# A change to a kernel

A Trainium2 kernel in raw Bass. Each change is traced through the code before it is run; then its result is given, and at the end why.

## The inputs

From the reference program:

~~~python
kernel_name = 'mk_perceiver_d2_seqx_r8_82b5a5'
~~~

The reference program's inputs, by name, type and shape:

~~~text
x: float32 [2, 128, 128]
ctx_1024: float32 [2, 2048, 128]
fside_BxSxS2_0: float32 [2, 128, 2048]
mask_1xSxS2_if1: int32 [1, 128, 2048]
mask_BxSxS2_ik1: int32 [2, 128, 2048]
L0_xattn_Wq: float32 [128, 128]
L0_xattn_bq: float32 [128]
L0_xattn_Wk: float32 [128, 128]
L0_xattn_bk: float32 [128]
L0_xattn_Wv: float32 [128, 128]
L0_xattn_bv: float32 [128]
L0_xattn_Wo: float32 [128, 128]
L0_xattn_bo: float32 [128]
L0_attn_W_write: float32 [128, 128]
L0_attn_W_read: float32 [128, 128]
L0_attn_decay: float32 []
L0_attn_log_alpha: float32 []
L0_ffn_w_gate: float32 [8, 128]
L0_ffn_w_fc: float32 [8, 64, 128]
L0_ffn_w_proj: float32 [8, 128, 64]
L1_xattn_wq_k: float32 [128, 128]
L1_xattn_wq_b: float32 [128]
L1_xattn_wk_k: float32 [128, 128]
L1_xattn_wk_b: float32 [128]
L1_xattn_wv_k: float32 [128, 128]
L1_xattn_wv_b: float32 [128]
L1_xattn_wo_k: float32 [128, 128]
L1_xattn_wo_b: float32 [128]
L1_attn_W_qkv: float32 [384, 128]
L1_attn_b_qkv: float32 [384]
L1_ffn_norm_g: float32 [128]
L1_ffn_norm_b: float32 [128]
L1_ffn_slot_g: float32 [128]
L1_ffn_slot_b: float32 [128]
L1_ffn_scale: float32 [1]
L1_ffn_slot_embeds: float32 [16, 64, 128]
L1_ffn_Wg: float32 [16, 128, 256]
L1_ffn_bg: float32 [16, 256]
L1_ffn_Wu: float32 [16, 128, 256]
L1_ffn_bu: float32 [16, 256]
L1_ffn_Wd: float32 [16, 256, 128]
L1_ffn_bd: float32 [16, 128]
~~~

## The kernel

This version passes the check below. Parts that the changes do not touch are left out, as marked.

~~~python
from contextlib import ExitStack
import concourse.bass as bass
from concourse import mybir
ALU = mybir.AluOpType
ACT = mybir.ActivationFunctionType
AX_X = mybir.AxisListType.X
F32 = mybir.dt.float32
BF16 = mybir.dt.bfloat16
I32 = mybir.dt.int32
B, N, D, T = 2, 128, 128, 2048
C = T // 128
HALF = T // 2
HEADS, DH = 16, 8
PARTS = 3
ROWS = PARTS * PARTS * DH
E0, I0 = 8, 64
E1, SLOTS, F1 = 16, 64, 256
# ... lines 18 to 22 left out
ITEMS = B * HEADS
# ... lines 24 to 30 stand in the diff
THIRD = (("wq1", 128), ("wo1", 128), ("wo1_b_rows", 128), ("wqkv_t", 384), ("bv_rows", 128), ("future", 128),
# ... lines 32 to 38 stand in the diff
mask1_ready s0_psum s0_masked s0_args s0_exp pt0_psum pt0_ready o0_psum o0_ready y0_psum x_ready
# ... lines 40 to 43 left out
scores_psum scores_masked exp_ready pt_psum pt_copied pg_dve pg_pool pv_psum heads_copied heads_psum
# ... lines 45 to 51 stand in the diff
    views, at = {}, 0
    for name, n in names:
        views[name] = packed[:, at:at + n]
        at += n
    return views
def build(nc, a, out, k_dram, q_dram):
    with ExitStack() as ctx:
        def sb(name, shape, dt=F32):
# ... lines 60 to 69 stand in the diff
        ctx_t = sb("ctx_t", [128, B, T])
# ... lines 71 to 73 left out
        k_parts = sb("k_parts", [128, PARTS, B, T], BF16)
        keys = sb("keys", [ROWS, RING, T], BF16)
        queries = sb("queries", [ROWS, HEADS, B * N], BF16)
        v = sb("v", [128, B, C, D])
        lg = sb("lg", [128, 2, T])
# ... lines 79 to 84 stand in the diff
        wg = ctx_t[:, :, :].rearrange("p b t -> p (b t)").rearrange("p (e f) -> p e f", e=E1)
# ... lines 86 to 91 left out
        xn = sb("xn", [128, B, D])
# ... lines 93 to 99 left out
        t0 = sb("t0", [128, B * N])
# ... lines 101 to 107 stand in the diff
        rowc = cols[:, 16:18]
        bqbk = cols[:, 18:19]
        alpha, lgam, e1col = cols[:, 19:20], cols[:, 20:21], cols[:, 21:22]
# ... lines 111 to 117 stand in the diff
        router = sb("router", [128, 8, B * E0])
        versus = sb("versus", [128, 3, B * E0 * E0])
        ps = ctx.enter_context(nc.psum_tensor("ps", [128, 8, 512], F32))
        def wide(slot):
            return ps[:, 2 * slot:2 * slot + 2, :].rearrange("p a n -> p (a n)")
        combine = lg[:, 0, :].rearrange("p (e b n) -> p e b n", e=E1, b=B)
        combine_t = lg[:, 1, :].rearrange("p (e n) -> p e n", e=E1)
        dispatch_t = pg[:, 0, :].rearrange("p (k n) -> p k n", k=16)
        dispatch = pg[:, 1, :].rearrange("p (b n) -> p b n", b=B)
        slots_t = mask1[:, 0, :].rearrange("p (e b n) -> p e b n", e=E1, b=B)
# ... lines 128 to 134 left out
        xt2 = xnt[:, :, 1:N + 1]
# ... lines 136 to 170 stand in the diff
            sp.dma_start(wu, a["wu"]).then_inc(s["wu_in"], 16)
            sp.dma_start(wd, a["wd"]).then_inc(s["wd_in"], 16)
            sp.dma_start(bd, a["bd"]).then_inc(s["bd_in"], 16)
            for i in range(RING, ITEMS):
                sp.wait_ge(s["scores_psum"], 2 * (i - RING) + 2)
                load_keys(i)
            sp.wait_ge(s["out_ready"], 2)
            sp.dma_start(out.rearrange("b n d -> n b d"), x[4]).then_inc(s["out_saved"], 16)
            sp.wait_ge(s["out_saved"], 16)
        @block.gpsimd
        def _(pool):
            chain = [0]
            def link(ins):
                chain[0] += 1
                ins.then_inc(s["pool_chain"], 1)
                pool.wait_ge(s["pool_chain"], chain[0])
            def inverse_root(k, n=B):
                pool.wait_ge(s["var_ready"], k + 1)
                pool.tensor_tensor(rstd[:, 0:n], ve[:, 0:n], minus_half[:, 0:n], ALU.pow).then_inc(s["rstd_ready"], 1)
# ... lines 190 to 193 left out
            def split(kb):
                b, half = kb // 2, kb % 2
                part = [k_parts[:, p, b, half * HALF:(half + 1) * HALF] for p in range(PARTS)]
                rest = k_full[:, kb % 2, :]
                pool.wait_ge(s["kp_copied"], kb + 1)
                link(pool.tensor_tensor(rest, rest, part[0], ALU.subtract))
# ... lines 200 to 215 stand in the diff
                    pool.wait_ge(s["pt_copied"], 2 * i + n + 1)
                    if n == 0 and i >= 2:
                        pool.wait_ge(s["pv_psum"], i - 1)
                    g = g_t[:, i // HEADS].rearrange("p c n -> p (c n)")[:, q * 512:(q + 1) * 512]
                    pool.tensor_tensor(pg[:, i % 2, q * 512:(q + 1) * 512], pc[:, n, :], g, ALU.mult)\
                        .then_inc(s["pg_pool"], 1)
# ... lines 222 to 224 left out
        def _(act):
            act.wait_ge(s["first_in"], 16)
            act.activation(e1col, w["decay"], ACT.Exp, scale=-1.0).then_inc(s["decay_exp"], 1)
            act.activation(alpha, w["log_alpha"], ACT.Exp).then_inc(s["decay_exp"], 1)
# ... lines 229 to 241 stand in the diff
                if kb >= 2:
                    act.wait_ge(s["k_parts"], kb - 1)
                act.activation(k_full[:, kb % 2, :], wide(kb % 2), ACT.Identity, bias=w["wk1_b"])
                act.activation(k_parts[:, 0, b, half * HALF:(half + 1) * HALF], wide(kb % 2), ACT.Identity,
                               bias=w["wk1_b"]).then_inc(s["kp_copied"], 1)
            act.wait_ge(s["logits_max"], 1)
            act.activation(router[:, 2, :], router[:, 1, :], ACT.Exp).then_inc(s["router_exp"], 1)
            act.wait_ge(s["h0_psum"], 1)
# ... lines 250 to 291 stand in the diff
                    act.wait_ge(s["hmid_ready"], 2 * (e - 1))
                for k in range(2):
                    act.activation(gate_h[:, e % 2, k, :], ps[:, 4 + e % 2, k * 128:(k + 1) * 128], ACT.Gelu,
                                   bias=w["bg"][:, 2 * e + k:2 * e + k + 1]).then_inc(s["gate_ready"], 1)
        @block.vector
        def _(dve):
            chain = [0]
            def link(ins):
                chain[0] += 1
                ins.then_inc(s["dve_chain"], 1)
                dve.wait_ge(s["dve_chain"], chain[0])
            norms = [0]
            def normalise(xin, xout, k, n=B):
                for b in range(n):
                    link(dve.bn_stats(stats[:, b, :], xin[:, b, :]))
                    link(dve.bn_aggr(mv[:, b, :], stats[:, b, :]))
                dve.tensor_scalar(ve[:, 0:n], mv[:, 0:n, 1:2].rearrange("p b o -> p (b o)"), EPS, None, ALU.add)\
                   .then_inc(s["var_ready"], 1)
                dve.wait_ge(s["rstd_ready"], k + 1)
                for b in range(n):
                    ins = dve.tensor_scalar(xout[:, b, :], xin[:, b, :], mv[:, b, 0:1], rstd[:, b:b + 1],
                                            ALU.subtract, ALU.mult)
                    if n == B:
                        ins.then_inc(s["xn_ready"], 1)
                    else:
                        ins.then_inc(s["se_ready"], 1)
# ... lines 318 to 327 stand in the diff
            keep_transpose(0)
            dve.wait_ge(s["decay_exp"], 1)
            dve.tensor_scalar(e1col, e1col, 1.0, None, ALU.add).then_inc(s["decay_one"], 1)
# ... lines 331 to 336 left out
            link(dve.tensor_tensor(xb[:, :, :], x[0], w["bo_rows"].unsqueeze(1).to_broadcast([128, B, D]), ALU.add))
# ... lines 338 to 355 left out
                dve.tensor_tensor(bias0[:, o], m0c[:, o], f, ALU.mult).then_inc(s["s0_args"], 1)
# ... lines 357 to 373 left out
            def keep_values(vb):
                b, half = vb // 2, vb % 2
                dve.wait_ge(s["vp_psum"], vb + 1)
                dve.tensor_tensor(v[:, b, half * 8:half * 8 + 8, :], wide(vb % 2).rearrange("p (c d) -> p c d", c=8),
                                  w["wv1_b_rows"].unsqueeze(1).to_broadcast([128, 8, D]), ALU.add)\
                   .then_inc(s["v_ready"], 1)
            dve.wait_ge(s["v0_psum"], 1)
            dve.tensor_copy(t0[:, :], ps[:, 7, 0:256]).then_inc(s["v0_ready"], 1)
# ... lines 382 to 403 stand in the diff
                return t.rearrange("p (b e) -> p b e", b=B)
# ... lines 405 to 409 left out
            dve.tensor_tensor(by_batch(shifted), by_batch(l), over_rest(top), ALU.subtract).then_inc(s["logits_max"], 1)
# ... lines 411 to 420 left out
            link(dve.scalar_tensor_tensor(out=wts, in0=rank, scalar=1.5, in1=ex, op0=ALU.is_lt, op1=ALU.mult))
# ... lines 422 to 438 stand in the diff
            link(dve.tensor_scalar(t0[:, :], ps[:, 5, 0:256], w["wq1_b"], -S1_SCALE, ALU.add, ALU.mult))
            link(dve.tensor_copy(q_split[:, 0, :], t0[:, :]))
# ... lines 441 to 446 stand in the diff
                   .then_inc(s["set_ready"], 1)
# ... lines 448 to 460 stand in the diff
            def by_group(i, n):
                q = 2 * n
                dve.wait_ge(s["pt_psum"], 4 * i + q + 1)
                if n == 0 and i >= 2:
                    dve.wait_ge(s["pv_psum"], i - 1)
# ... lines 466 to 482 stand in the diff
            dve.wait_ge(s["wo_psum"], 1)
# ... lines 484 to 488 left out
            dve.tensor_scalar(t0[:, :], ps[:, 7, 0:256], w["bq_self"], -S0_SCALE, ALU.add, ALU.mult).then_inc(s["q2_ready"], 1)
            dve.wait_ge(s["v2_psum"], 1)
            dve.tensor_tensor(t2[:, :].rearrange("p (b n) -> p b n", b=B), ps[:, 3, 0:256].rearrange("p (b n) -> p b n", b=B),
                              w["bv_rows"].unsqueeze(1).to_broadcast([128, B, D]), ALU.add).then_inc(s["v2_ready"], 1)
            dve.wait_ge(s["cs_psum"], 1)
            for b in range(B):
                dve.tensor_tensor_reduce(lg[:, 0, b * N:(b + 1) * N], ps[:, 4, b * N:(b + 1) * N], w["future"], 1.0, FAR,
                                         ALU.add, ALU.min, m2[:, b:b + 1]).then_inc(s["cs_masked"], 1)
# ... lines 497 to 505 left out
            dve.tensor_scalar(t0[:, :], ps[:, 6, 0:256], w["norm_g"], w["norm_b"], ALU.mult, ALU.add).then_inc(s["xft_ready"], 1)
# ... lines 507 to 532 stand in the diff
                    dve.wait_ge(s["y_psum"], e - 1)
                dve.tensor_tensor(eo[:, e % 2, :], ps[:, 2 + e % 2, 0:128], bd[:, e, :], ALU.add).then_inc(s["eo_ready"], 1)
            dve.wait_ge(s["bd_in"], 16)
# ... lines 536 to 552 left out
        def _(pe):
            mm, tp = pe.matmul, pe.transpose
# ... lines 555 to 585 left out
            def project_keys(kb):
                b, half = kb // 2, kb % 2
                if kb < 2:
                    pe.wait_ge(s["s0_masked"], 3 + kb)
                else:
                    pe.wait_ge(s["kp_copied"], kb - 1)
                for n in range(2):
                    ins = mm(ps[:, 2 * half + n, :], w["wk1"],
                             ctx_t[:, b, half * HALF + n * 512:half * HALF + (n + 1) * 512], start=True, stop=True)
                ins.then_inc(s["kp_psum"], 1)
            def project_values(vb):
                b, half = vb // 2, vb % 2
                if vb < 2:
                    pe.wait_ge(s["kp_copied"], 3 + vb)
                else:
                    pe.wait_ge(s["v_ready"], vb - 1)
                for c in range(8):
                    t = (half * 8 + c) * 128
                    ins = mm(ps[:, 2 * half + c // 4, (c % 4) * 128:(c % 4 + 1) * 128], ctx_t[:, b, t:t + 128], w["wv1"],
                             start=True, stop=True)
# ... lines 606 to 612 stand in the diff
                for q in range(4):
# ... lines 614 to 616 left out
                    for n in range(4):
# ... lines 618 to 625 stand in the diff
                    ins = mm(ps[:, 6, b * N:(b + 1) * N], ctx_r[:, b, c, :], pg[:, b, c * 128:(c + 1) * 128],
                             start=(c == 0), stop=(c == C - 1))
                ins.then_inc(s["o0_psum"], 1)
# ... lines 629 to 635 stand in the diff
                ins = mm(ps[:, 7, b * N:(b + 1) * N], xt(b), w["ww_t"], start=True, stop=True)
            ins.then_inc(s["v0_psum"], 1)
# ... lines 638 to 655 stand in the diff
                ins = mm(ps[:, 7, b * E0:(b + 1) * E0], xt(b), w["wgate_t"], start=True, stop=True)
            ins.then_inc(s["rl_psum"], 1)
# ... lines 658 to 664 stand in the diff
                    at = b * 512 + k * 128
# ... lines 666 to 673 left out
            transpose_rows(3, 6)
# ... lines 675 to 689 stand in the diff
                    at = half * HALF + n * 512
                    ins = mm(ps[:, 2 * half + n, :], queries[:, h, b * N:(b + 1) * N], keys[:, i % RING, at:at + 512],
# ... lines 692 to 747 stand in the diff
            ins.then_inc(s["att_psum"], 1)
# ... lines 749 to 754 left out
            mm(ps[:, 7, 0:256], w["wqkv_t"][:, 0:128], xt2, start=True, stop=True).then_inc(s["q2_psum"], 1)
            mm(ps[:, 5, 0:256], w["wqkv_t"][:, 128:256], xt2, start=True, stop=True).then_inc(s["k2_psum"], 1)
# ... lines 757 to 774 left out
            pe.wait_ge(s["xft_ready"], 1)
# ... lines 776 to 802 stand in the diff
                    pe.wait_ge(s["gate_ready"], 2 * (e - 1))
# ... lines 804 to 838 left out
def kernel(**inputs):
# ... lines 840 to 843 left out
    def rows(vector):
# ... lines 845 to 850 stand in the diff
    select = np.zeros((128, 4, DH), f)
# ... lines 852 to 855 left out
    qkv_b = i["L1_attn_b_qkv"]
    parts = {
# ... lines 858 to 865 left out
# ... lines 866 to 882 stand in the diff
# ... lines 883 to 892 left out
    for name, array in arrays.items():
# ... lines 894 to 900 stand in the diff
    return r.results[0]["out_0"]
~~~

## The check

Each version is built for the chip and then run in the instruction-level simulator with its race detector on. The run must end, and the outputs must be finite and agree with the reference within bounds. A version can fail by a data race, a semaphore race, a deadlock, NaN or inf, wrong values, a read of memory that it has not written, or a refusal by the build. The simulator fills memory that was never written with NaN and refuses most reads of bytes that still belong to an earlier tile.

## Change 1, to the kernel above

~~~diff
--- before.py
+++ after.py
@@ -24,7 +24,8 @@
 RING = 4
 S0_SCALE = float(D) ** -0.5
 S1_SCALE = float(DH) ** -0.5
-FIRST = (("ident", 128), ("x", B * D), ("wq_t", 128), ("wk_t", 128), ("wv_t", 128), ("wo", 128), ("bo_rows", 128),
+START = (("ident", 128), ("x", B * D))
+FIRST = (("wq_t", 128), ("wk_t", 128), ("wv_t", 128), ("wo", 128), ("bo_rows", 128),
          ("bq", 1), ("bk", 1), ("bv", 1), ("decay", 1), ("log_alpha", 1), ("wk1_b", 1))
 SECOND = (("wk1", 128), ("wv1", 128), ("wv1_b_rows", 128), ("steps", 128), ("causal", 128), ("ww_t", 128), ("wr_t", 128),
           ("wgate_t", E0), ("lower", E0 * E0), ("wfc_t", E0 * I0), ("wproj_t", E0 * I0))
@@ -32,7 +33,7 @@
          ("select", 4 * DH), ("norm_g_rows", 128), ("norm_b_rows", 128), ("bg", 2 * E1), ("bu", 2 * E1),
          ("wq1_b", 1), ("bq_self", 1), ("bk_self", 1), ("norm_g", 1), ("norm_b", 1), ("slot_g", 1), ("slot_b", 1), ("scale", 1))
 SIGNALS = """
-first_in second_in third_in ctxt_in0 ctxt_in1 ctxr_in mask0_in mask1_in g_in slots_in wg_in wu_in wd_in bd_in
+start_in first_in second_in third_in ctxt_in0 ctxt_in1 ctxr_in mask0_in mask1_in g_in slots_in wg_in wu_in wd_in bd_in
 ones_set dve_chain pool_chain
 var_ready rstd_ready xn_ready xnt_psum xnt_ready
 fold_src fold_psum fold_ready qp_psum qp_ready row_psum xb_ready
@@ -45,7 +46,7 @@
 at_ready att_psum att_ready wo_psum
 q2_psum k2_psum v2_psum q2_ready k2_ready v2_ready cs_psum cs_masked cs_exp pst_psum pst_ready ys_psum
 se_rstd se_ready se_psum set_ready xf_ready xft_ready
-ln_psum ln_max combine_exp ls_psum ls_shift dispatch_exp dispatch_ready dt_psum dt_dve dt_act ct_psum ct_dve ct_act
+ln_psum ln_max combine_exp ls_psum ls_max dispatch_exp dispatch_ready dt_psum dt_dve ct_psum ct_dve ct_act
 sl_psum sl_dve sl_act g_psum u_psum gate_ready hmid_ready eo_psum eo_ready y_psum out_ready out_saved
 """.split()
 def columns(packed, names):
@@ -60,10 +61,11 @@
             return ctx.enter_context(nc.sbuf_tensor(name, shape, dt))
         s = {name: ctx.enter_context(nc.semaphore(name)) for name in SIGNALS}
         keys_in = [s[f"keys_in{i}"] for i in range(RING)]
+        start = sb("start", [128, sum(n for _, n in START)])
         first = sb("first", [128, sum(n for _, n in FIRST)])
-        second = sb("second", [128, sum(n for _, n in SECOND)])
+        second = sb("second", [128, T])
         third = sb("third", [128, sum(n for _, n in THIRD)])
-        w = {**columns(first, FIRST), **columns(second, SECOND), **columns(third, THIRD)}
+        w = {**columns(start, START), **columns(first, FIRST), **columns(second, SECOND), **columns(third, THIRD)}
         ident = w["ident"]
         ones = sb("ones", [128, 128])
         minus_half = sb("minus_half", [128, 8])
@@ -79,6 +81,7 @@
         pg = sb("pg", [128, 2, T])
         pc = sb("pc", [128, 2, 512])
         se_t = sb("se_t", [128, NS])
+        ring = [lg[:, 0, :], lg[:, 1, :], second[:, :]]
         mask0 = g_t[:, 1].rearrange("p c n -> p (c n)")
         k_full = g_t[:, 0].rearrange("p (u c) n -> p u (c n)", u=2)
         se = pc[:, :, :].rearrange("p a (k d) -> p (a k) d", d=D)
@@ -101,7 +104,7 @@
         t1 = sb("t1", [128, B * N])
         t2 = sb("t2", [128, B * N])
         q_split = sb("q_split", [128, PARTS, B * N], BF16)
-        heads_sb = sb("heads_sb", [128, 512])
+        heads_sb = sb("heads_sb", [128, 256])
         cols = sb("cols", [128, 96])
         m0 = cols[:, 0:4]
         flag, nflag, bias0, m0c, den0, rinv0 = (cols[:, 4 + 2 * i:6 + 2 * i] for i in range(6))
@@ -111,7 +114,7 @@
         m2, den2, rinv2 = cols[:, 22:24], cols[:, 24:26], cols[:, 26:28]
         m_c, den_c, rinv_c = cols[:, 28:30], cols[:, 30:32], cols[:, 32:34]
         sg, sbias = cols[:, 34:35], cols[:, 35:36]
-        mn = cols[:, 36:40]
+        mn = cols[:, 72:78]
         d_max, d_sum = cols[:, 40:56], cols[:, 56:72]
         den1 = sb("den1", [128, ITEMS])
         rinv1 = sb("rinv1", [128, ITEMS])
@@ -136,35 +139,36 @@
         block = ctx.enter_context(nc.Block())
         @block.sync
         def _(sp):
+            sp.dma_start(start[:, :], a["start"]).then_inc(s["start_in"], 16)
             sp.dma_start(first[:, :], a["first"]).then_inc(s["first_in"], 16)
             sp.dma_start(ctx_t[:, 0, :], a["ctx_t"][:, 0, :]).then_inc(s["ctxt_in0"], 16)
             sp.dma_start(mask0.bitcast(I32), a["mask0"]).then_inc(s["mask0_in"], 16)
             sp.dma_start(ctx_t[:, 1, :], a["ctx_t"][:, 1, :]).then_inc(s["ctxt_in1"], 16)
-            sp.dma_start(second[:, :], a["second"]).then_inc(s["second_in"], 16)
+            sp.dma_start(second[:, 0:sum(n for _, n in SECOND)], a["second"]).then_inc(s["second_in"], 16)
             sp.dma_start(ctx_r[:, :, :, :], a["ctx_r"]).then_inc(s["ctxr_in"], 16)
             sp.dma_start(se, a["slots"]).then_inc(s["slots_in"], 16)
             sp.dma_start(third[:, :], a["third"]).then_inc(s["third_in"], 16)
             sp.dma_start(mask1[:, :, :].bitcast(I32), a["mask1"]).then_inc(s["mask1_in"], 16)
             for b in range(B):
                 sp.wait_ge(s["k_parts"], 2 * b + 2)
-                sp.dma_start(k_dram[b].rearrange("a r t -> r a t"), k_parts[:, :, b, :]).then_inc(s["k_saved"], 16)
+                for p in range(PARTS):
+                    sp.dma_start(k_dram[b, :, p], k_parts[:, p, b, :]).then_inc(s["k_saved"], 16)
             sp.wait_ge(s["s0_masked"], 4)
             sp.dma_start(g_t[:, :, :, :], a["g_t"]).then_inc(s["g_in"], 16)
             def load_keys(i):
                 b, h = i // HEADS, i % HEADS
-                for r in range(PARTS):
-                    sp.dma_start(keys[24 * r:24 * r + 24, i % RING, :], k_dram[b, :, DH * h:DH * h + DH, :])\
-                      .then_inc(keys_in[i % RING], 16)
-            sp.wait_ge(s["k_saved"], 32)
+                sp.dma_start(keys[:, i % RING, :], k_dram[b, h].rearrange("p d t -> (p d) t").unsqueeze(0)
+                             .to_broadcast([PARTS, PARTS * DH, T])).then_inc(keys_in[i % RING], 16)
+            sp.wait_ge(s["k_saved"], 16 * B * PARTS)
             for i in range(RING):
                 load_keys(i)
             sp.wait_ge(s["q_parts"], 1)
-            sp.dma_start(q_dram.rearrange("a r n -> r a n"), q_split[:, :, :]).then_inc(s["q_saved"], 16)
+            sp.dma_start(q_dram.rearrange("r p n -> p r n"), q_split[:, :, :]).then_inc(s["q_saved"], 16)
             sp.wait_ge(s["q_saved"], 16)
             for r in range(PARTS):
-                for p in range(PARTS):
-                    sp.dma_start(queries[24 * r + 8 * p:24 * r + 8 * p + 8, :, :],
-                                 q_dram[r].rearrange("(h d) n -> d h n", d=DH)).then_inc(s["queries_in"], 16)
+                sp.dma_start(queries[24 * r:24 * r + 24, :, :],
+                             q_dram[r].rearrange("(d h) n -> d (h n)", d=DH).unsqueeze(0)
+                             .to_broadcast([PARTS, DH, HEADS * B * N])).then_inc(s["queries_in"], 16)
             sp.wait_ge(s["vp_psum"], 4)
             sp.dma_start(wg, a["wg"]).then_inc(s["wg_in"], 16)
             sp.wait_ge(s["o0_psum"], 2)
@@ -200,16 +204,16 @@
                 link(pool.tensor_scalar(part[1], rest, 1.0, 0.0, ALU.mult, ALU.add))
                 pool.tensor_tensor(part[2], rest, part[1], ALU.subtract).then_inc(s["k_parts"], 1)
             split(0)
+            inverse_root(1)
             split(1)
-            inverse_root(1)
+            inverse_root(2)
             split(2)
-            inverse_root(2, 8)
-            split(3)
-            inverse_root(3)
-            inverse_root(4)
             pool.wait_ge(s["mask1_in"], 16)
             pool.tensor_scalar(mask1[:, :, :], mask1[:, :, :].bitcast(I32), -MASKED, MASKED, ALU.mult, ALU.add)\
                 .then_inc(s["mask1_ready"], 1)
+            inverse_root(3)
+            split(3)
+            inverse_root(4, 8)
             pool.wait_ge(s["g_in"], 16)
             for i in range(ITEMS):
                 for n, q in enumerate((1, 3)):
@@ -229,13 +233,13 @@
             act.wait_ge(s["decay_one"], 1)
             act.activation(lgam, e1col, ACT.Ln).then_inc(s["decay_log"], 1)
             act.wait_ge(s["decay_log"], 1)
+            for b in range(B):
+                act.wait_ge(s["s0_args"], b + 1)
+                act.activation(lg[:, b, :], lg[:, b, :], ACT.Exp, bias=bias0[:, b:b + 1], scale=nflag[:, b:b + 1],
+                               accum_out=den0[:, b:b + 1]).then_inc(s["s0_exp"], 1)
             act.wait_ge(s["second_in"], 16)
             act.wait_ge(s["decay_one"], 2)
             act.activation(w["steps"], w["steps"], ACT.Exp, scale=lgam).then_inc(s["decay_log"], 1)
-            for b in range(B):
-                act.wait_ge(s["s0_args"], b + 1)
-                act.activation(lg[:, b, :], lg[:, b, :], ACT.Exp, bias=bias0[:, b:b + 1], scale=nflag[:, b:b + 1],
-                               accum_out=den0[:, b:b + 1]).then_inc(s["s0_exp"], 1)
             for kb in range(4):
                 b, half = kb // 2, kb % 2
                 act.wait_ge(s["kp_psum"], kb + 1)
@@ -250,42 +254,48 @@
             act.activation(hid, ps[:, 4:6, :].rearrange("p a n -> p (a n)"), ACT.Gelu).then_inc(s["gelu0_ready"], 1)
             def exponentials(i):
                 act.wait_ge(s["scores_masked"], 2 * i + 2)
-                act.activation(lg[:, i % 2, :], lg[:, i % 2, :], ACT.Exp, bias=mn[:, 2 * (i % 2) + 1:2 * (i % 2) + 2],
+                act.activation(ring[i % 3], ring[i % 3], ACT.Exp, bias=mn[:, 2 * (i % 3) + 1:2 * (i % 3) + 2],
                                scale=-1.0, accum_out=den1[:, i:i + 1]).then_inc(s["exp_ready"], 1)
+            def copy_quarter(i, n):
+                act.wait_ge(s["pt_psum"], 4 * i + 2 * n + 2)
+                if i > 0:
+                    act.wait_ge(s["pg_pool"], 2 * (i - 1) + n + 1)
+                act.activation(pc[:, n, :], ps[:, 7 if n else 5, :], ACT.Copy).then_inc(s["pt_copied"], 1)
+            def copy_heads(g):
+                act.wait_ge(s["pv_psum"], 2 * g + 2)
+                if g:
+                    act.wait_ge(s["heads_psum"], g)
+                act.activation(heads_sb[:, :], ps[:, 6, 0:256], ACT.Copy).then_inc(s["heads_copied"], 1)
             exponentials(0)
             for i in range(ITEMS):
-                for n in range(2):
-                    act.wait_ge(s["pt_psum"], 4 * i + 2 * n + 2)
-                    if i > 0:
-                        act.wait_ge(s["pg_pool"], 2 * (i - 1) + n + 1)
-                    act.activation(pc[:, n, :], ps[:, 5, :], ACT.Copy).then_inc(s["pt_copied"], 1)
                 if i + 1 < ITEMS:
                     exponentials(i + 1)
-                if i % 4 == 0 and i:
-                    act.wait_ge(s["pv_psum"], i)
-                    act.activation(heads_sb[:, :], ps[:, 6, :], ACT.Copy).then_inc(s["heads_copied"], 1)
-            act.wait_ge(s["pv_psum"], ITEMS)
-            act.wait_ge(s["heads_psum"], ITEMS // 4 - 1)
-            act.activation(heads_sb[:, :], ps[:, 6, :], ACT.Copy).then_inc(s["heads_copied"], 1)
+                copy_quarter(i, 0)
+                if i % 2 and i >= 3:
+                    copy_heads((i - 3) // 2)
+                copy_quarter(i, 1)
+            copy_heads(ITEMS // 2 - 1)
             act.wait_ge(s["k2_psum"], 1)
             act.activation(t1[:, :], ps[:, 5, 0:256], ACT.Identity, bias=w["bk_self"]).then_inc(s["k2_ready"], 1)
             for b in range(B):
                 act.wait_ge(s["cs_masked"], b + 1)
                 act.activation(lg[:, 0, b * N:(b + 1) * N], lg[:, 0, b * N:(b + 1) * N], ACT.Exp, bias=m2[:, b:b + 1],
                                scale=-1.0, accum_out=den2[:, b:b + 1]).then_inc(s["cs_exp"], 1)
+            for g in range(4):
+                act.wait_ge(s["ls_max"], g + 1)
+                for t in range(4 * g, 4 * g + 4):
+                    ins = act.activation(dispatch_t[:, t, :], ps[:, 4 + g, (t % 4) * N:(t % 4 + 1) * N], ACT.Exp,
+                                         bias=d_max[:, t:t + 1], accum_out=d_sum[:, t:t + 1])
+                ins.then_inc(s["dispatch_exp"], 1)
             for b in range(B):
                 act.wait_ge(s["ln_max"], b + 1)
-                act.activation(combine[:, :, b, :], wide(b).rearrange("p (e n) -> p e n", e=E1), ACT.Exp, bias=m_c[:, b:b + 1],
-                               accum_out=den_c[:, b:b + 1]).then_inc(s["combine_exp"], 1)
-            act.wait_ge(s["ls_shift"], 1)
-            act.activation(pg[:, 0, :], pg[:, 0, :], ACT.Exp).then_inc(s["dispatch_exp"], 1)
-            act.wait_ge(s["ct_psum"], 1)
-            act.activation(lg[:, 1, 1024:2048], wide(3), ACT.Copy).then_inc(s["ct_act"], 1)
-            act.wait_ge(s["dt_psum"], 1)
-            act.activation(dispatch[:, 1, :], wide(1), ACT.Copy).then_inc(s["dt_act"], 1)
+                act.activation(combine[:, :, b, :], wide(b).rearrange("p (e n) -> p e n", e=E1), ACT.Exp,
+                               bias=m_c[:, b:b + 1], accum_out=den_c[:, b:b + 1]).then_inc(s["combine_exp"], 1)
             act.wait_ge(s["sl_psum"], 2)
             act.activation(slots_t[:, :, 1, :], wide(1).rearrange("p (e n) -> p e n", e=E1), ACT.Copy)\
                .then_inc(s["sl_act"], 1)
+            act.wait_ge(s["ct_psum"], 2)
+            act.activation(lg[:, 1, 1024:2048], wide(3), ACT.Copy).then_inc(s["ct_act"], 1)
             for e in range(E1):
                 act.wait_ge(s["g_psum"], e + 1)
                 if e >= 2:
@@ -318,10 +328,11 @@
             def keep_transpose(k):
                 dve.wait_ge(s["xnt_psum"], k + 1)
                 dve.tensor_copy(xt2, ps[:, 6, 0:256].rearrange("p (b n) -> p b n", b=B)).then_inc(s["xnt_ready"], 1)
+            dve.wait_ge(s["start_in"], 16)
+            normalise(x[0], xn, 0)
             dve.wait_ge(s["first_in"], 16)
             dve.tensor_tensor(t2[:, 0:1], w["bq"], w["bk"], ALU.mult).then_inc(s["fold_src"], 1)
             dve.tensor_scalar(wob[:, :], w["wo"], w["bv"], None, ALU.mult).then_inc(s["fold_src"], 1)
-            normalise(x[0], xn, 0)
             dve.wait_ge(s["fold_psum"], 1)
             dve.tensor_copy(folds[:, 0:387], ps[:, 7, 0:387]).then_inc(s["fold_ready"], 1)
             dve.wait_ge(s["ones_set"], 2)
@@ -382,22 +393,15 @@
             dve.wait_ge(s["st_psum"], 1)
             dve.tensor_tensor(t1[:, :].rearrange("p (b n) -> p b n", b=B), ps[:, 4, 0:256].rearrange("p (b n) -> p b n", b=B),
                               w["steps"].unsqueeze(1).to_broadcast([128, B, N]), ALU.mult).then_inc(s["sm_ready"], 1)
-            keep_values(0)
             dve.wait_ge(s["rd_psum"], 1)
             dve.tensor_copy(t2[:, :], ps[:, 5, 0:256]).then_inc(s["rd_ready"], 1)
-            keep_values(1)
             dve.wait_ge(s["ro_psum"], 1)
             link(dve.scalar_tensor_tensor(out=xb[:, :, :].rearrange("p b d -> p (b d)"), in0=ps[:, 6, 0:256], scalar=alpha,
                                           in1=xn[:, :, :].rearrange("p b d -> p (b d)"), op0=ALU.mult, op1=ALU.add))
             link(dve.tensor_tensor(x[2][:, :, :], x[1][:, :, :], xb[:, :, :], ALU.add))
-            dve.wait_ge(s["slots_in"], 16)
-            dve.wait_ge(s["third_in"], 16)
-            normalise(se, se, 2, 8)
-            link(dve.tensor_tensor(sg, w["slot_g"], w["scale"], ALU.mult))
-            link(dve.tensor_tensor(sbias, w["slot_b"], w["scale"], ALU.mult))
-            normalise(x[2], xn, 3)
+            normalise(x[2], xn, 2)
             keep_transpose(2)
-            keep_values(2)
+            keep_values(0)
             l, shifted, ex, rank, wts, gates = (router[:, i, :] for i in (0, 1, 2, 3, 4, 5))
             pair, top = router[:, 6, 0:B], router[:, 7, 0:B]
             def by_batch(t):
@@ -422,17 +426,19 @@
             link(dve.tensor_reduce(pair, by_batch(wts), AX_X, ALU.add))
             link(dve.reciprocal(pair, pair))
             link(dve.tensor_tensor(by_batch(gates), by_batch(wts), over_rest(pair), ALU.mult))
+            keep_values(1)
             dve.wait_ge(s["gelu0_ready"], 1)
             dve.tensor_tensor(hid.rearrange("p (g i) -> p g i", i=I0), hid.rearrange("p (g i) -> p g i", i=I0),
                               gates.unsqueeze(2).to_broadcast([128, B * E0, I0]), ALU.mult).then_inc(s["hw_ready"], 1)
-            keep_values(3)
+            keep_values(2)
             for b in range(B):
                 dve.wait_ge(s["ht_psum"], b + 1)
                 dve.tensor_copy(lg[:, 1, b * 512:(b + 1) * 512], ps[:, 6 + b, :]).then_inc(s["ht_ready"], 1)
             dve.wait_ge(s["f0_psum"], 1)
             link(dve.tensor_tensor(x[3][:, :, :].rearrange("p b d -> p (b d)"), ps[:, 4, 0:256],
                                    x[2][:, :, :].rearrange("p b d -> p (b d)"), ALU.add))
-            normalise(x[3], xn, 4)
+            dve.wait_ge(s["third_in"], 16)
+            normalise(x[3], xn, 3)
             keep_transpose(3)
             link(dve.tensor_tensor(xb[:, :, :], x[3][:, :, :], w["wo1_b_rows"].unsqueeze(1).to_broadcast([128, B, D]), ALU.add))
             dve.wait_ge(s["q1_psum"], 1)
@@ -441,6 +447,11 @@
             link(dve.tensor_tensor(t0[:, :], t0[:, :], q_split[:, 0, :], ALU.subtract))
             link(dve.tensor_copy(q_split[:, 1, :], t0[:, :]))
             dve.tensor_tensor(q_split[:, 2, :], t0[:, :], q_split[:, 1, :], ALU.subtract).then_inc(s["q_parts"], 1)
+            keep_values(3)
+            dve.wait_ge(s["slots_in"], 16)
+            normalise(se, se, 4, 8)
+            link(dve.tensor_tensor(sg, w["slot_g"], w["scale"], ALU.mult))
+            link(dve.tensor_tensor(sbias, w["slot_b"], w["scale"], ALU.mult))
             for n in range(2):
                 dve.wait_ge(s["se_psum"], n + 1)
                 dve.tensor_scalar(se_t[:, n * 512:(n + 1) * 512], ps[:, 6 + n, :], sg, sbias, ALU.mult, ALU.add)\
@@ -448,13 +459,13 @@
             dve.wait_ge(s["mask1_ready"], 1)
             dve.wait_ge(s["g_in"], 16)
             def mask_scores(i, half):
-                b, slot = i // HEADS, 2 * (i % 2) + half
+                b, slot = i // HEADS, 2 * (i % 3) + half
                 dve.wait_ge(s["scores_psum"], 2 * i + half + 1)
-                if half == 0 and i >= 2:
-                    dve.wait_ge(s["pt_psum"], 4 * (i - 1))
+                if half == 0 and i >= 3:
+                    dve.wait_ge(s["pt_psum"], 4 * (i - 2))
                 if half:
                     dve.wait_ge(s["scores_masked"], 2 * i + 1)
-                dve.tensor_tensor_reduce(lg[:, i % 2, half * HALF:(half + 1) * HALF], wide(half),
+                dve.tensor_tensor_reduce(ring[i % 3][:, half * HALF:(half + 1) * HALF], wide(half),
                                          mask1[:, b, half * HALF:(half + 1) * HALF], 1.0,
                                          mn[:, slot - 1:slot] if half else FAR, ALU.add, ALU.min, mn[:, slot:slot + 1])\
                    .then_inc(s["scores_masked"], 1)
@@ -466,17 +477,18 @@
                 g = g_t[:, i // HEADS].rearrange("p c n -> p (c n)")[:, q * 512:(q + 1) * 512]
                 dve.tensor_tensor(pg[:, i % 2, q * 512:(q + 1) * 512], ps[:, 4, :], g, ALU.mult)\
                    .then_inc(s["pg_dve"], 1)
-            mask_scores(0, 0)
-            mask_scores(0, 1)
+            for i in range(2):
+                mask_scores(i, 0)
+                mask_scores(i, 1)
             for i in range(ITEMS):
                 for n in range(2):
-                    if i + 1 < ITEMS:
-                        mask_scores(i + 1, n)
+                    if i + 2 < ITEMS:
+                        mask_scores(i + 2, n)
                     by_group(i, n)
             dve.wait_ge(s["exp_ready"], ITEMS)
             link(dve.reciprocal(rinv1[:, :], den1[:, :]))
-            dve.wait_ge(s["heads_psum"], ITEMS // 4)
-            dve.tensor_tensor(t0[:, :].rearrange("p (i d) -> p i d", d=DH), ps[:, 7, 0:256].rearrange("p (i d) -> p i d", d=DH),
+            dve.wait_ge(s["heads_psum"], ITEMS // 2)
+            dve.tensor_tensor(t0[:, :].rearrange("p (i d) -> p i d", d=DH), ps[:, 6, 256:512].rearrange("p (i d) -> p i d", d=DH),
                               rinv1[:, :].unsqueeze(2).to_broadcast([128, ITEMS, DH]), ALU.mult).then_inc(s["at_ready"], 1)
             dve.wait_ge(s["att_psum"], 1)
             dve.tensor_copy(t1[:, :], ps[:, 4, 0:256]).then_inc(s["att_ready"], 1)
@@ -507,26 +519,32 @@
             link(dve.tensor_tensor(xb[:, :, :], xn[:, :, :], w["norm_g_rows"].unsqueeze(1).to_broadcast([128, B, D]), ALU.mult))
             dve.tensor_tensor(xb[:, :, :], xb[:, :, :], w["norm_b_rows"].unsqueeze(1).to_broadcast([128, B, D]), ALU.add)\
                .then_inc(s["xf_ready"], 1)
-            dve.wait_ge(s["ls_psum"], 1)
-            lsp = ps[:, 4:8, :].rearrange("p a (k n) -> p (a k) n", n=N)
-            link(dve.tensor_reduce(d_max, lsp, AX_X, ALU.max))
-            dve.tensor_tensor(dispatch_t, lsp, d_max.unsqueeze(2).to_broadcast([128, 16, N]), ALU.subtract)\
-               .then_inc(s["ls_shift"], 1)
+            for g in range(4):
+                dve.wait_ge(s["ls_psum"], g + 1)
+                dve.tensor_reduce(d_max[:, 4 * g:4 * g + 4], ps[:, 4 + g, :].rearrange("p (t n) -> p t n", n=N), AX_X, ALU.max,
+                                  negate=True).then_inc(s["ls_max"], 1)
             for b in range(B):
                 dve.wait_ge(s["ln_psum"], b + 1)
                 dve.tensor_reduce(m_c[:, b:b + 1], wide(b), AX_X, ALU.max, negate=True).then_inc(s["ln_max"], 1)
-            dve.wait_ge(s["dispatch_exp"], 1)
-            link(dve.tensor_reduce(d_sum, dispatch_t, AX_X, ALU.add))
-            link(dve.reciprocal(d_sum, d_sum))
-            dve.tensor_tensor(dispatch_t, dispatch_t, d_sum.unsqueeze(2).to_broadcast([128, 16, N]), ALU.mult)\
-               .then_inc(s["dispatch_ready"], 1)
+            def keep_dispatch(g):
+                dve.wait_ge(s["dt_psum"], g + 1)
+                dve.tensor_copy(dispatch.rearrange("p b (k n) -> p k b n", n=128)[:, 2 * g:2 * g + 2],
+                                ps[:, 4 + g, :].rearrange("p (k b n) -> p k b n", k=2, b=B)).then_inc(s["dt_dve"], 1)
+            for g in range(4):
+                dve.wait_ge(s["dispatch_exp"], g + 1)
+                group = slice(4 * g, 4 * g + 4)
+                link(dve.reciprocal(d_sum[:, group], d_sum[:, group]))
+                dve.tensor_tensor(dispatch_t[:, group, :], dispatch_t[:, group, :],
+                                  d_sum[:, group].unsqueeze(2).to_broadcast([128, 4, N]), ALU.mult)\
+                   .then_inc(s["dispatch_ready"], 1)
+                if g:
+                    keep_dispatch(g - 1)
+            keep_dispatch(3)
+            dve.wait_ge(s["sl_psum"], 1)
+            dve.tensor_copy(slots_t[:, :, 0, :], wide(0).rearrange("p (e n) -> p e n", e=E1)).then_inc(s["sl_dve"], 1)
             dve.wait_ge(s["ct_psum"], 1)
             dve.tensor_copy(lg[:, 1, 0:1024], wide(2)).then_inc(s["ct_dve"], 1)
-            dve.wait_ge(s["dt_psum"], 1)
-            dve.tensor_copy(dispatch[:, 0, :], wide(0)).then_inc(s["dt_dve"], 1)
             link(dve.reciprocal(rinv_c, den_c))
-            dve.wait_ge(s["sl_psum"], 1)
-            dve.tensor_copy(slots_t[:, :, 0, :], wide(0).rearrange("p (e n) -> p e n", e=E1)).then_inc(s["sl_dve"], 1)
             def add_down_bias(e):
                 dve.wait_ge(s["eo_psum"], e + 1)
                 if e >= 2:
@@ -606,7 +624,6 @@
                 ins.then_inc(s["vp_psum"], 1)
             pe.wait_ge(s["second_in"], 16)
             project_keys(0)
-            project_keys(1)
             pe.wait_ge(s["ctxr_in"], 16)
             for b in range(B):
                 pe.wait_ge(s["s0_exp"], b + 1)
@@ -618,8 +635,6 @@
                         c = 4 * q + n
                         ins = tp(ps[:, 4 + t % 2, n * 128:(n + 1) * 128], lg[:, b, c * 128:(c + 1) * 128], ident)
                     ins.then_inc(s["pt0_psum"], 1)
-                if b == 0:
-                    project_keys(2)
                 for c in range(C):
                     if c % 4 == 0:
                         pe.wait_ge(s["pt0_ready"], 4 * b + c // 4 + 1)
@@ -629,7 +644,7 @@
                 pe.wait_ge(s["o0_ready"], b + 1)
                 mm(ps[:, 7, b * N:(b + 1) * N], t1[:, b * N:(b + 1) * N], folds[:, 128:256], start=True, stop=True)\
                     .then_inc(s["y0_psum"], 1)
-            project_keys(3)
+            project_keys(1)
             transpose_rows(1, 2)
             pe.wait_ge(s["xnt_ready"], 2)
             for b in range(B):
@@ -638,18 +653,18 @@
             for b in range(B):
                 ins = mm(ps[:, 4, b * N:(b + 1) * N], xnt[:, b, 0:N], xt(b), start=True, stop=True)
             ins.then_inc(s["st_psum"], 1)
-            project_values(0)
+            project_keys(2)
             pe.wait_ge(s["v0_ready"], 1)
             pe.wait_ge(s["sm_ready"], 1)
             for b in range(B):
                 ins = mm(ps[:, 5, b * N:(b + 1) * N], t0[:, b * N:(b + 1) * N], t1[:, b * N:(b + 1) * N], start=True, stop=True)
             ins.then_inc(s["rd_psum"], 1)
-            project_values(1)
             pe.wait_ge(s["rd_ready"], 1)
             for b in range(B):
                 ins = mm(ps[:, 6, b * N:(b + 1) * N], t2[:, b * N:(b + 1) * N], w["wr_t"], start=True, stop=True)
             ins.then_inc(s["ro_psum"], 1)
-            project_values(2)
+            project_keys(3)
+            project_values(0)
             transpose_rows(2, 4)
             pe.wait_ge(s["xnt_ready"], 3)
             for b in range(B):
@@ -658,7 +673,8 @@
             for b in range(B):
                 ins = mm(ps[:, 4 + b, :], xt(b), w["wfc_t"], start=True, stop=True)
             ins.then_inc(s["h0_psum"], 1)
-            project_values(3)
+            project_values(1)
+            project_values(2)
             pe.wait_ge(s["hw_ready"], 1)
             for b in range(B):
                 for k in range(4):
@@ -675,15 +691,11 @@
             pe.wait_ge(s["xnt_ready"], 4)
             pe.wait_ge(s["third_in"], 16)
             mm(ps[:, 5, 0:256], w["wq1"], xt2, start=True, stop=True).then_inc(s["q1_psum"], 1)
-            pe.wait_ge(s["se_ready"], 8)
-            for n in range(2):
-                for k in range(4):
-                    ins = tp(ps[:, 6 + n, k * 128:(k + 1) * 128], se[:, 4 * n + k, :], ident)
-                ins.then_inc(s["se_psum"], 1)
+            project_values(3)
             def scores(i, half):
                 b, h = i // HEADS, i % HEADS
                 if half == 0:
-                    pe.wait_ge(keys_in[i % RING], 48 * (i // RING + 1))
+                    pe.wait_ge(keys_in[i % RING], 16 * (i // RING + 1))
                 if i >= 1:
                     pe.wait_ge(s["scores_masked"], 2 * i + half - 1)
                 for n in range(2):
@@ -692,56 +704,64 @@
                              start=True, stop=True)
                 ins.then_inc(s["scores_psum"], 1)
             def transpose_quarter(i, q):
+                bank = (4, 5, 4, 7)[q]
                 if q == 0:
                     pe.wait_ge(s["exp_ready"], i + 1)
-                t = 2 * i + q // 2
-                if t >= 1:
-                    pe.wait_ge(s["pt_copied" if q % 2 else "pg_dve"], t)
+                if bank == 4 and (i or q):
+                    pe.wait_ge(s["pg_dve"], 2 * i + q // 2)
+                elif bank != 4 and i:
+                    pe.wait_ge(s["pt_copied"], 2 * (i - 1) + q // 2 + 1)
                 for n in range(4):
                     c = 4 * q + n
-                    ins = tp(ps[:, 4 + q % 2, n * 128:(n + 1) * 128], lg[:, i % 2, c * 128:(c + 1) * 128], ident)
+                    ins = tp(ps[:, bank, n * 128:(n + 1) * 128], ring[i % 3][:, c * 128:(c + 1) * 128], ident)
                 ins.then_inc(s["pt_psum"], 1)
             def weigh_values(i):
                 b, h = i // HEADS, i % HEADS
-                if i % 4 == 0 and i:
-                    pe.wait_ge(s["heads_copied"], i // 4)
+                if i % 2 == 0 and i:
+                    pe.wait_ge(s["heads_copied"], i // 2)
                 for q in range(4):
                     pe.wait_ge(s["pg_pool" if q % 2 else "pg_dve"], 2 * i + q // 2 + 1)
                     for j in range(4):
                         c = 4 * q + j
-                        ins = mm(ps[32 * j:32 * j + 32, 6, (h % 4) * 128:(h % 4 + 1) * 128],
+                        ins = mm(ps[32 * j:32 * j + 32, 6, (h % 2) * 128:(h % 2 + 1) * 128],
                                  v[:, b, c, 32 * (h // 4):32 * (h // 4) + 32], pg[:, i % 2, c * 128:(c + 1) * 128],
                                  start=(q == 0), stop=(q == 3))
                 ins.then_inc(s["pv_psum"], 1)
             def gather_heads(g):
                 pe.wait_ge(s["heads_copied"], g + 1)
-                for n in range(4):
-                    i = 4 * g + n
-                    ins = mm(ps[:, 7, i * DH:(i + 1) * DH], heads_sb[:, n * 128:(n + 1) * 128],
-                             w["select"][:, n * DH:(n + 1) * DH], start=True, stop=True)
+                for n in range(2):
+                    i = 2 * g + n
+                    ins = mm(ps[:, 6, 256 + i * DH:256 + (i + 1) * DH], heads_sb[:, n * 128:(n + 1) * 128],
+                             w["select"][:, (i % 4) * DH:(i % 4 + 1) * DH], start=True, stop=True)
                 ins.then_inc(s["heads_psum"], 1)
-            pe.wait_ge(s["queries_in"], 16 * 9)
+            pe.wait_ge(s["queries_in"], 16 * PARTS)
             pe.wait_ge(s["v_ready"], 4)
+            for i in range(2):
+                scores(i, 0)
+                scores(i, 1)
+            pe.wait_ge(s["se_ready"], 8)
+            for n in range(2):
+                for k in range(4):
+                    ins = tp(ps[:, 6 + n, k * 128:(k + 1) * 128], se[:, 4 * n + k, :], ident)
+                ins.then_inc(s["se_psum"], 1)
+            scores(2, 0)
+            scores(2, 1)
             pe.wait_ge(s["set_ready"], 2)
-            scores(0, 0)
-            scores(0, 1)
-            scores(1, 0)
-            scores(1, 1)
             for i in range(ITEMS):
                 transpose_quarter(i, 0)
                 transpose_quarter(i, 1)
-                if i + 2 < ITEMS:
-                    scores(i + 2, 0)
+                if i + 3 < ITEMS:
+                    scores(i + 3, 0)
                 transpose_quarter(i, 2)
                 transpose_quarter(i, 3)
-                if i + 2 < ITEMS:
-                    scores(i + 2, 1)
+                if i + 3 < ITEMS:
+                    scores(i + 3, 1)
                 if i >= 1:
                     weigh_values(i - 1)
-                if i % 4 == 1 and i > 4:
-                    gather_heads(i // 4 - 1)
+                if i % 2 and i >= 3:
+                    gather_heads((i - 3) // 2)
             weigh_values(ITEMS - 1)
-            gather_heads(ITEMS // 4 - 1)
+            gather_heads(ITEMS // 2 - 1)
             pe.wait_ge(s["at_ready"], 1)
             for b in range(B):
                 ins = tp(ps[:, 4, b * N:(b + 1) * N], t0[:, b * N:(b + 1) * N], ident)
@@ -776,27 +796,28 @@
             for k in range(8):
                 ins = mm(ps[:, 4 + k // 2, (k % 2) * 256:(k % 2 + 1) * 256], se_t[:, k * 128:(k + 1) * 128], t0[:, :],
                          start=True, stop=True)
-            ins.then_inc(s["ls_psum"], 1)
+                if k % 2:
+                    ins.then_inc(s["ls_psum"], 1)
             for b in range(B):
                 for n in range(2):
                     ins = mm(ps[:, 2 * b + n, :], t0[:, b * N:(b + 1) * N], se_t[:, n * 512:(n + 1) * 512], start=True, stop=True)
                 ins.then_inc(s["ln_psum"], 1)
+            for g in range(4):
+                pe.wait_ge(s["dispatch_ready"], g + 1)
+                for t in range(4):
+                    ins = tp(ps[:, 4 + g, t * 128:(t + 1) * 128], dispatch_t[:, 4 * g + t, :], ident)
+                ins.then_inc(s["dt_psum"], 1)
+            pe.wait_ge(s["xf_ready"], 1)
             pe.wait_ge(s["combine_exp"], 2)
-            pe.wait_ge(s["ls_shift"], 1)
-            for e in range(E1):
-                ins = tp(ps[:, 4 + e // 4, (e % 4) * 128:(e % 4 + 1) * 128], combine[:, e, :, :].rearrange("p b n -> p (b n)"), ident)
-            ins.then_inc(s["ct_psum"], 1)
-            pe.wait_ge(s["dispatch_ready"], 1)
-            for k in range(8):
-                for b in range(B):
-                    ins = tp(ps[:, 2 * b + k // 4, (k % 4) * 128:(k % 4 + 1) * 128], dispatch_t[:, 2 * k + b, :], ident)
-            ins.then_inc(s["dt_psum"], 1)
-            pe.wait_ge(s["xf_ready"], 1)
-            for b in range(B):
-                pe.wait_ge(s["dt_act" if b else "dt_dve"], 1)
+            pe.wait_ge(s["dt_dve"], 4)
+            for b in range(B):
                 for n in range(2):
                     ins = mm(ps[:, 2 * b + n, :], xb[:, b, :], dispatch[:, b, n * 512:(n + 1) * 512], start=True, stop=True)
                 ins.then_inc(s["sl_psum"], 1)
+            for e in range(E1):
+                ins = tp(ps[:, 4 + e // 4, (e % 4) * 128:(e % 4 + 1) * 128], combine[:, e, :, :].rearrange("p b n -> p (b n)"), ident)
+                if e % 8 == 7:
+                    ins.then_inc(s["ct_psum"], 1)
             def up(e):
                 rhs = slots_t[:, e, :, :]
                 if e >= 2:
@@ -845,6 +866,8 @@
         return np.broadcast_to(vector.reshape(1, -1), (128, vector.size))
     def col(vector):
         return vector.reshape(128, 1)
+    def by_width(matrix):
+        return matrix.reshape(-1, HEADS, DH).transpose(0, 2, 1).reshape(-1, 128)
     f = np.float32
     j, p = np.arange(N)[:, None], np.arange(N)[None, :]
     e, o = np.arange(E0)[:, None], np.arange(E0)[None, :]
@@ -866,17 +889,18 @@
         "wgate_t": i["L0_ffn_w_gate"].T, "lower": rows((o < e).astype(f).reshape(-1)),
         "wfc_t": i["L0_ffn_w_fc"].reshape(E0 * I0, D).T,
         "wproj_t": i["L0_ffn_w_proj"].transpose(0, 2, 1).reshape(4, 128, D).transpose(1, 0, 2).reshape(128, 4 * D),
-        "wq1": i["L1_xattn_wq_k"], "wo1": i["L1_xattn_wo_k"], "wo1_b_rows": rows(i["L1_xattn_wo_b"]),
+        "wq1": by_width(i["L1_xattn_wq_k"]), "wo1": i["L1_xattn_wo_k"], "wo1_b_rows": rows(i["L1_xattn_wo_b"]),
         "wqkv_t": i["L1_attn_W_qkv"].T, "bv_rows": rows(qkv_b[256:384]),
         "future": np.where(p > j, f(CAUSAL), f(0)).astype(f), "select": select.reshape(128, 4 * DH),
         "norm_g_rows": rows(i["L1_ffn_norm_g"]), "norm_b_rows": rows(i["L1_ffn_norm_b"]),
         "bg": i["L1_ffn_bg"].reshape(2 * E1, 128).T, "bu": i["L1_ffn_bu"].reshape(2 * E1, 128).T,
-        "wq1_b": col(i["L1_xattn_wq_b"]), "bq_self": col(qkv_b[0:128]), "bk_self": col(qkv_b[128:256]),
+        "wq1_b": col(by_width(i["L1_xattn_wq_b"][None])[0]), "bq_self": col(qkv_b[0:128]), "bk_self": col(qkv_b[128:256]),
         "norm_g": col(i["L1_ffn_norm_g"]), "norm_b": col(i["L1_ffn_norm_b"]), "slot_g": col(i["L1_ffn_slot_g"]),
         "slot_b": col(i["L1_ffn_slot_b"]), "scale": rows(i["L1_ffn_scale"]),
     }
     c = i["ctx_1024"]
     arrays = {
+        "start": np.concatenate([parts[n] for n, _ in START], axis=1),
         "first": np.concatenate([parts[n] for n, _ in FIRST], axis=1),
         "second": np.concatenate([parts[n] for n, _ in SECOND], axis=1),
         "third": np.concatenate([parts[n] for n, _ in THIRD], axis=1),
@@ -894,7 +918,7 @@
         feeds[f"in_{name}"] = array = np.ascontiguousarray(array)
         aps[name] = nc.dram_tensor(f"in_{name}", array.shape, mybir.dt.from_np(array.dtype), kind="ExternalInput").ap()
     out = nc.dram_tensor("out_0", (B, N, D), F32, kind="ExternalOutput").ap()
-    k_dram = nc.dram_tensor("k_dram", (B, PARTS, 128, T), BF16, kind="Internal").ap()
+    k_dram = nc.dram_tensor("k_dram", (B, HEADS, PARTS, DH, T), BF16, kind="Internal").ap()
     q_dram = nc.dram_tensor("q_dram", (PARTS, 128, B * N), BF16, kind="Internal").ap()
     build(nc, aps, out, k_dram, q_dram)
     r = run(nc, [feeds], core_ids=[0])
~~~

### Trace

1. Hunks in order.
- `START` splits `ident` and `x` off `FIRST`, with new semaphore `start_in`; `ls_shift`, `dt_act` go and `ls_max` comes.
- `second` widens to `T` columns. `ring` has three buffers, `lg[:, 0]`, `lg[:, 1]` and `second`. `heads_sb` is 256 wide. `mn` moves to `cols[:, 72:78]`.
- SP: `k_dram` is laid out per head, loads are broadcast, `keys_in` counts 16 per load, `queries_in` 48, `k_saved` 96.
- Pool: the order of `inverse_root`, `split` and the mask1 conversion changes.
- ACT: s0 exponentials precede `steps`; copies use banks 5 and 7; heads go in pairs; dispatch and combine are regrouped.
- DVE: `x[0]` is normalised before `first_in`; `keep_values` and the `se` normalisation move later; `mask_scores` runs two items ahead.
- PE: `project_*` move; `se` transposes go behind four `scores` calls; quarters use banks 4, 5, 4, 7; heads gather into bank 6; the tail is regrouped.
- Host: `by_width`, `start`, `k_dram` shape.

2. Space. SECOND is 7*128 + 8 + 64 + 512 + 512 = 1992 columns; 2048 adds 56 columns, 224 bytes. `heads_sb` gives back 1024 bytes. `start` plus `first` equals the former `first`. The total falls.

3. Is `start` written before its reads? `sp.dma_start(start...)` increments `start_in` to 16, and DVE waits `start_in` 16 before `normalise(x[0], xn, 0)`. `rstd_ready` and `xn_ready` follow. The PE lines for the first transposes are left out; any transpose of `xn` behind `xn_ready` also follows `start_in`.

4. Does `mn` at 72:78 overlap another column? The printed slices of `cols` end with `d_sum` at 56:72, and `cols` has 96 columns. Slots 2*(i%3)+half run 0..5. No overlap in the printed lines.

5. Key layout. `k_dram[b, :, p]` has HEADS*DH*T = 16*8*2048 elements, as `k_parts[:, p, b, :]` has 128*2048. Row h*8+d is feature 8h+d. `load_keys` reads `k_dram[b, h]` as 24 rows, repeated 3 times, for 72 rows of `keys`. That equals ROWS = 72. The source broadcast is allowed: the Trainium skill's DMA page says a source may repeat, and destination partitions are dim 0 of `keys`. Increments: 2*3*16 = 96 = `16 * B * PARTS`.

6. Queries. `by_width` puts column d*16+h at the place of old 8h+d, so `(d h) n` is right and `(h n)` merges at stride 256. Counts: three DMAs, 48 = `16 * PARTS`. The bias goes through the same permutation.

7. Pool order against the others. `split(0)` needs `kp_copied` 1, from `project_keys(0)`, behind `s0_masked` 3. `inverse_root(1)` waits `var_ready` 2. `split(1)` needs `project_keys(1)`, which PE issues before `transpose_rows(1, 2)`. `inverse_root(2)` waits `var_ready` 3, behind `ro_psum`; PE reaches that after `project_keys(2)`, which waits only `kp_copied` 1. `split(2)` then has `kp_copied` 3. ACT for kb=3 waits `k_parts` 2, given by `split(1)`. `inverse_root(3)` waits `var_ready` 4; DVE gets there through `keep_values(0..2)`, for which PE waits `kp_copied` 3 and 4 and `v_ready` 1. No cycle here. `split(3)` then brings `k_parts` to 4, SP saves b=1 and loads `g_t`.

8. Values. PE `project_values(3)` after q1 waits `v_ready` 2 and gives `vp_psum` 4; DVE's `keep_values(3)` comes after `q_parts`. PE then waits `queries_in` 48, needing only `q_parts`, and `v_ready` 4. Both are met. DVE goes on to `normalise(se, se, 4, 8)`, and Pool's fifth root is reachable after `split(3)`.

9. Start of the scores on PE. The new order is
`for i in range(2): scores(i, 0); scores(i, 1)`, then `pe.wait_ge(s["se_ready"], 8)`, the `se` transposes with `.then_inc(s["se_psum"], 1)`, then `scores(2, 0)`.
Inside `scores`: `if i >= 1: pe.wait_ge(s["scores_masked"], 2 * i + half - 1)`.
By hand: `scores(0, 0)` has no such wait, `scores_psum` 1. `scores(0, 1)` likewise, `scores_psum` 2. `scores(1, 0)` waits `scores_masked` 2+0-1 = 1.

10. Who brings `scores_masked` to 1, and can it be reached? Only `mask_scores` on DVE increments it. DVE order after `keep_values(3)`: `slots_in`, `normalise(se, ...)`, `sg`, `sbias`, then `for n in range(2): dve.wait_ge(s["se_psum"], n + 1)` with the write of `se_t` and `set_ready`. Then come `mask1_ready` and `g_in`, and only afterwards `mask_scores(0, 0)`.
DVE therefore needs `se_psum` 1 before its first increment of `scores_masked`. `se_psum` is incremented only by the PE transposes, behind `scores(1, 1)` in the PE queue, and PE stands at `scores(1, 0)`. The ring is closed: PE at `scores_masked` 1 with value 0, DVE at `se_psum` 1 with value 0.

11. Could another engine break it? The printed ACT and Pool code increments neither semaphore. ACT waits `scores_masked` 2 in `exponentials(0)`; Pool waits `pt_copied` 1; SP waits `scores_psum` 4 for or before key reload. The replaced order had the `se` transposes before `scores(0, 0)`, so the wait was satisfiable there. The stall does not depend on timing.

12. Anything earlier? `second` as `ring[2]` is first overwritten by `mask_scores(2, 0)`, after the stall, and behind `scores_psum` 5, which follows `project_values(3)`. Banks 0 to 3 at `scores(0, *)` follow `v_ready` 4. `steps` is exponentiated by ACT before `sm_ready`'s product, by the `decay_log` wait in left-out lines. Bank 6, shared by value products and gathered heads, is used only after the stall.

13. Weighing. The certain fault is the PE and DVE cycle on `scores_masked` and `se_psum`; it is met on every schedule before the first item of the second cross attention. A refusal of the reshaped DMA operands is a small alternative, since element counts agree. Forecast: the run hangs.

Verdict before the run: it deadlocks (chance of passing: 2 in 100).

### Result

The version deadlocked.

~~~text
DeadlockException: Deadlock detected!
simulate(): machine quiescent with 43 timeline(s) still parked — deadlock:
  core 0 I-1048: parked on SemWait { wait: SyncWait { sync_type: semaphore, id: 204, ant_name: Some("se_psum"), wait_mode: sem_ge_imm, wait_value: Some(1), wait_reg: None }, receive_overhead_ns: 7 }
  core 0 I-1870: parked on SemWait { wait: SyncWait { sync_type: semaphore, id: 177, ant_name: Some("scores_masked"), wait_mode: sem_ge_imm, wait_value: Some(1), wait_reg: None }, receive_overhead_ns: 29 }
  core 0 I-192: parked on SemWait { wait: SyncWait { sync_type: semaphore, id: 180, ant_name: Some("pt_copied"), wait_mode: sem_ge_imm, wait
~~~

## Trying a fix

Steps 9 and 10 found it: I-1870 waits for `scores_masked` 1, the count that `scores(1, 0)` asks for, and I-1048 waits for `se_psum` 1, the DVE wait before `mask_scores`. The parked `pt_copied` wait of I-192 only follows; there the message is cut.

~~~diff
--- before.py
+++ after.py
@@ -737,7 +737,6 @@
             pe.wait_ge(s["queries_in"], 16 * PARTS)
             pe.wait_ge(s["v_ready"], 4)
-            for i in range(2):
-                scores(i, 0)
-                scores(i, 1)
+            scores(0, 0)
+            scores(0, 1)
             pe.wait_ge(s["se_ready"], 8)
             for n in range(2):
@@ -745,6 +744,7 @@
                     ins = tp(ps[:, 6 + n, k * 128:(k + 1) * 128], se[:, 4 * n + k, :], ident)
                 ins.then_inc(s["se_psum"], 1)
-            scores(2, 0)
-            scores(2, 1)
+            for i in range(1, 3):
+                scores(i, 0)
+                scores(i, 1)
             pe.wait_ge(s["set_ready"], 2)
             for i in range(ITEMS):
~~~

`scores(0, 0)` and `scores(0, 1)` have no `scores_masked` wait, so PE reaches the `se` transposes, DVE passes `se_psum` and then masks item 0, which releases `scores(1, 0)`. Banks 6 and 7 stay apart from the scores in 0 to 3, and no count changes. The steady loop closes on paper with three buffers. The remaining risk is the regrouped tail, hidden so far: the copies of banks 4 to 7 against `up`, whose waits are partly left out. Chance of passing: 84 in 100.

The patched version passed the check.

The run confirms that the cycle is gone and that no other fault showed in the simulator; the patched version was not run on a chip. The patch cures the fault with one block moved. It gives up having `scores(1, 0)` and `scores(1, 1)` queued ahead of the `se` transposes; item 0 stays ahead. Placing the transposes before all scores, as the original did, would break the same cycle. The forecast's worry about `up` was a guess at left-out waits.

## Why change 1 failed

The deciding rule comes from the code: each increment stands behind the other engine's unsatisfied wait, and an engine's queue does not pass a wait. The original kernel issued the `se` transposes before any score, so the same waits could be met. The Trainium skill's page on debugging hangs names an unsatisfiable set of semaphore waits as a cause of kernel hangs, so a chip would hang too (not run).

The trace in hindsight. The trace's forecast was right, by the right cause. Steps 9 and 10 decided it.

Step 8 is false in "needing only `q_parts`": before the query loads SP also waits `k_parts` 2 and 4, `s0_masked` 4, `k_saved` 96 and `q_saved` 16. All are reachable: the first three by the waits step 7 follows, the last two by the DMAs SP has then issued.

Step 11 holds for SP too: the reload with i = 4 waits `scores_psum` 2, which is met, and the one with i = 5 waits 4, which is not.

Step 3's remark on the PE transposes and step 12's on `decay_log` rest on left-out lines. Step 12's last sentence holds for the sharing only: bank 6 itself is written before the stall, for one by the products that signal `ro_psum`. The patched version keeps the broadcast loads, so the build's acceptance of the operands doubted in step 13 is settled. It also keeps the three-buffer `ring` and the bank 6 sharing, which pass in the simulator only.

To carry over. When a block is moved later on one engine's queue, list the waits in the calls now ahead of it and check whether their producer, directly or through other engines, first waits for the moved block. A prefetch loop deepened past its unguarded items needs this check from its first guarded item on.
